# A change to a kernel

A Trainium2 kernel in Tile for eight cores. Each change is traced through the code before it is run; then its result is given, and at the end why.

## The inputs

From the reference program:

~~~python
kernel_name = 'mk_conv_preact_d4_conv_nhwc256_4b056c'
~~~

The reference program's inputs, by name, type and shape, before any split over the cores:

~~~text
x: bfloat16 [16, 64, 64, 256]
L0_conv_embeddings: bfloat16 [256, 1024]
L1_conv_Wf: bfloat16 [256, 32]
L1_conv_bf: bfloat16 [32]
L1_conv_Wg: bfloat16 [256, 32]
L1_conv_bg: bfloat16 [32]
L1_conv_Wh: bfloat16 [256, 256]
L1_conv_bh: bfloat16 [256]
L2_conv_w1: bfloat16 [256]
L2_conv_b1: bfloat16 [1]
L2_conv_w2: bfloat16 [256]
L2_conv_b2: bfloat16 [1]
L2_conv_w3: bfloat16 [256]
L2_conv_b3: bfloat16 [1]
L3_conv_w_qkv: bfloat16 [256, 384]
L3_conv_w_out: bfloat16 [128, 256]
L3_conv_b_out: bfloat16 [256]
L3_conv_gamma: bfloat16 [256]
L3_conv_beta: bfloat16 [256]
~~~

## The kernel

This version passes the check below.

~~~python
from concourse import bass, mybir
from concourse.libnrt import get_dma_mask_from_physical, logical_to_physical_core_id, PhysicalAddress, TRN2_NUM_CORES_PER_NODE
from concourse.masks import make_identity, make_block_diagonal
F32 = mybir.dt.float32
BF = mybir.dt.bfloat16
U32 = mybir.dt.uint32
ALU = mybir.AluOpType
ACT = mybir.ActivationFunctionType
AX = mybir.AxisListType
NSM = 2
NG = 8
NT = 4
NK = NG * NT
T = 512
C = 256
KC = 1024
GROUPS = [list(range(8))]
def input_shard_spec():
    return {"x": (("core_a", "core_b", "hbm"), None, None, None)}
def kernel(tc, ins, outs):
    nc = tc.nc
    V, S, G, PE = nc.vector, nc.scalar, nc.gpsimd, nc.tensor
    out = outs[0]
    with (
        tc.sbuf_pool(name="const", bufs=1) as cp,
        tc.sbuf_pool(name="work", bufs=2) as wp,
        tc.psum_pool(name="pss", bufs=2) as pss,
        tc.psum_pool(name="psm", bufs=3) as psm,
        tc.psum_pool(name="psf", bufs=1) as psf,
        tc.tile_pool(name="dram", bufs=1, space=bass.MemoryType.DRAM) as dp,
    ):
        def mm(shape, dt=F32):
            return psm.tile(shape, dt, name="mm", tag="mm")
        xs = []
        for s in range(NSM):
            xs.append([cp.tile([128, NT, C], BF, name=f"x{s}_{g}") for g in range(NG)])
        for s in range(NSM):
            xin = ins["x"][s].rearrange("a b c -> (a b) c").rearrange("(g t p) c -> g p t c", p=128, t=NT)
            for g in range(NG):
                nc.sync.dma_start(out=xs[s][g][:], in_=xin[g])
        ident = cp.tile([128, 128], BF, name="ident")
        make_identity(nc, ident[:])
        identf = cp.tile([128, 128], F32, name="identf")
        make_identity(nc, identf[:])
        onesf = cp.tile([128, 128], F32, name="onesf")
        V.memset(onesf[:], 1.0)
        onesb = cp.tile([128, 128], BF, name="onesb")
        V.memset(onesb[:], 1.0)
        halff = cp.tile([128, 128], F32, name="halff")
        V.memset(halff[:], -0.5)
        mhalf = cp.tile([128, 16], F32, name="mhalf")
        V.memset(mhalf[:], -0.5)
        bd8 = cp.tile([128, 128], F32, name="bd8")
        make_block_diagonal(nc, bd8[:], 8)
        bgrp = cp.tile([128, 128], F32, name="bgrp")
        V.tensor_scalar(bgrp[:], bd8[:], 1.0 / (8 * 4096), None, ALU.mult)
        bd32 = cp.tile([128, 128], F32, name="bd32")
        make_block_diagonal(nc, bd32[:], 32)
        bd32s = bd32[:].rearrange("p (h e) -> p h e", h=4)
        emb = cp.tile([128, 2, KC], BF, name="emb")
        nc.scalar.dma_start(out=emb[:], in_=ins["L0_conv_embeddings"].rearrange("(k p) n -> p k n", p=128))
        wfg = cp.tile([128, 2, 64], BF, name="wfg")
        wh0 = wp.tile([128, 2, C], BF, name="sc", bufs=2)
        w3 = cp.tile([128, 2, 3], BF, name="w3")
        wqkv = cp.tile([128, 2, 384], BF, name="wqkv")
        wout = cp.tile([128, C], BF, name="wout")
        bfg = cp.tile([64, 1], BF, name="bfg")
        bhb = cp.tile([128, C], BF, name="bhb")
        b3 = cp.tile([128, 3], BF, name="b3")
        gam = cp.tile([128, C], BF, name="gam")
        bet = cp.tile([128, C], BF, name="bet")
        brow0 = cp.tile([1, C], BF, name="brow0")
        with nc.allow_non_contiguous_dma(reason="small weight vectors"):
            q = nc.scalar
            q.dma_start(out=wfg[:, :, 0:32], in_=ins["L1_conv_Wf"].rearrange("(k p) n -> p k n", p=128))
            q.dma_start(out=wfg[:, :, 32:64], in_=ins["L1_conv_Wg"].rearrange("(k p) n -> p k n", p=128))
            q.dma_start(out=wh0[:], in_=ins["L1_conv_Wh"].rearrange("(k p) n -> p k n", p=128))
            q.dma_start(out=wqkv[:], in_=ins["L3_conv_w_qkv"].rearrange("(k p) n -> p k n", p=128))
            q.dma_start(out=wout[:], in_=ins["L3_conv_w_out"][:, :])
            for i in range(3):
                q.dma_start(out=w3[:, :, i:i + 1], in_=ins[f"L2_conv_w{i + 1}"].rearrange("(k p o) -> p k o", p=128, o=1))
                q.dma_start(out=b3[:, i:i + 1], in_=ins[f"L2_conv_b{i + 1}"].rearrange("(o n) -> o n", o=1).to_broadcast([128, 1]))
            q.dma_start(out=bfg[0:32, :], in_=ins["L1_conv_bf"].rearrange("(n o) -> n o", o=1))
            q.dma_start(out=bfg[32:64, :], in_=ins["L1_conv_bg"].rearrange("(n o) -> n o", o=1))
            for t, n in ((bhb, "L1_conv_bh"), (gam, "L3_conv_gamma"), (bet, "L3_conv_beta")):
                q.dma_start(out=t[:], in_=ins[n].rearrange("(o n) -> o n", o=1).to_broadcast([128, C]))
            q.dma_start(out=brow0[:], in_=ins["L3_conv_b_out"].rearrange("(o n) -> o n", o=1))
        nse = cp.tile([128, KC], F32, name="nse")
        for h in range(2):
            esq = wp.tile([128, 2, 512], F32, name="sc", bufs=2)
            V.tensor_tensor(esq[:], emb[:, :, h * 512:(h + 1) * 512], emb[:, :, h * 512:(h + 1) * 512], ALU.mult)
            ps = mm([128, 512])
            for ch in range(2):
                PE.matmul(ps[:], halff[:], esq[:, ch, :], start=ch == 0, stop=ch == 1)
            V.tensor_copy(nse[:, h * 512:(h + 1) * 512], ps[:])
        tab = dp.tile([KC, C], BF, name="tab")
        tabs = wp.tile([128, 8, C], BF, name="sc", bufs=2)
        for kb in range(8):
            ps = mm([128, C], BF)
            for ch in range(2):
                PE.transpose(ps[:, ch * 128:(ch + 1) * 128], emb[:, ch, kb * 128:(kb + 1) * 128], ident[:])
            S.copy(tabs[:, kb, :], ps[:])
        nc.sync.dma_start(out=tab[:, :].rearrange("(k p) c -> p k c", p=128), in_=tabs[:])
        wh = cp.tile([128, 2, C], BF, name="wh")
        V.tensor_scalar(wh[:], wh0[:], 0.5, None, ALU.mult)
        bh = cp.tile([128, 2, C], F32, name="bh")
        for i in range(2):
            V.tensor_scalar(bh[:, i, :], bhb[:], 0.5, None, ALU.mult)
        b3f = cp.tile([128, 3], F32, name="b3f")
        V.tensor_copy(b3f[:], b3[:])
        bfgf = cp.tile([64, 1], F32, name="bfgf")
        V.tensor_copy(bfgf[:], bfg[:])
        wcat = cp.tile([128, 2 * C], BF, name="wcat")
        wtmp = wp.tile([128, C], F32, name="sc", bufs=2)
        wmean = cp.tile([128, 1], F32, name="wmean")
        V.tensor_reduce(wmean[:], wout[:], AX.X, ALU.add)
        V.tensor_scalar(wmean[:], wmean[:], -1.0 / C, None, ALU.mult)
        V.tensor_scalar(wtmp[:], wout[:], wmean[:], None, ALU.add)
        V.tensor_copy(wcat[:, 0:C], wtmp[:])
        V.tensor_tensor(wcat[:, C:], wtmp[:], gam[:], ALU.mult)
        brow = cp.tile([1, 2 * C], BF, name="brow")
        btmp = cp.tile([1, C], F32, name="btmp")
        bmean = cp.tile([1, 1], F32, name="bmean")
        V.tensor_reduce(bmean[:], brow0[:], AX.X, ALU.add)
        V.tensor_scalar(bmean[:], bmean[:], -1.0 / C, None, ALU.mult)
        V.tensor_scalar(btmp[:], brow0[:], bmean[:], 0.25, ALU.add, ALU.mult)
        V.tensor_copy(brow[:, 0:C], btmp[:])
        V.tensor_tensor(brow[:, C:], btmp[:], gam[0:1, :], ALU.mult)
        attn = []
        zcol = []
        for i in range(2):
            a = cp.tile([128, NT, 128], BF, name=f"attn{i}")
            G.memset(a[:], 0.0)
            attn.append(a)
            a = cp.tile([128, NK, 128], BF, name=f"zcol{i}")
            V.memset(a[:], 0.0)
            zcol.append(a)
        vext = []
        for i in range(2):
            a = cp.tile([128, NT, 130], BF, name=f"vext{i}")
            V.memset(a[:, :, 128:130], 1.0)
            vext.append(a)
        def copy(eng, o, i):
            if eng == "v":
                V.tensor_copy(o, i)
            else:
                S.copy(o, i)
        def new_sg():
            return wp.tile([128, NG, 4], F32, name="sg", bufs=3)
        def square(xt, eng):
            sq = wp.tile([128, NT, C], BF, name="sq", bufs=2)
            if eng == "s":
                S.activation(sq[:], xt[:], ACT.Square)
            else:
                (V if eng == "v" else G).tensor_tensor(sq[:], xt[:], xt[:], ALU.mult)
            return sq
        def sums(sg, g, xt, sq, ceng="v"):
            st = mm([128, 2, 2])
            for k, src in enumerate((xt, sq)):
                for ch in range(2):
                    for t in range(NT):
                        PE.matmul(st[:, ch, k:k + 1], src[:, t, ch * 128:(ch + 1) * 128], onesb[:, 0:1],
                                  start=t == 0, stop=t == NT - 1)
            copy(ceng, sg[:, g, :], st[:].rearrange("p b c -> p (b c)"))
        def stat(sg, g, xt, eng, lag, ceng="v"):
            sq = square(xt, eng)
            for _ in range(lag):
                yield
            sums(sg, g, xt, sq, ceng)
            yield
        def stat_fin(d, key, sg):
            gp = mm([128, 4])
            for r in range(NG):
                PE.matmul(gp[:], bgrp[:], sg[:, r, :], start=r == 0, stop=r == NG - 1)
            mv = wp.tile([128, 2, 2], F32, name="mv", bufs=4)
            V.tensor_copy(mv[:].rearrange("p a b -> p (a b)"), gp[:])
            rs = wp.tile([128, 2], F32, name="rs", bufs=4)
            nm = wp.tile([128, 2], F32, name="nm", bufs=4)
            V.tensor_tensor(rs[:], mv[:, :, 0], mv[:, :, 0], ALU.mult)
            V.tensor_tensor(rs[:], mv[:, :, 1], rs[:], ALU.subtract)
            V.tensor_scalar(rs[:], rs[:], 0.0, 1e-5, ALU.max, ALU.add)
            G.tensor_tensor(rs[:], rs[:], mhalf[:, 0:2], ALU.pow)
            yield
            V.scalar_tensor_tensor(nm[:], mv[:, :, 0], -1.0, rs[:], ALU.mult, ALU.mult)
            d[key] = (rs, nm)
            yield
        def normT(xt, rn, eng, hold=None):
            rs, nm = rn
            ps = mm([128, 2, T], BF)
            for ch in range(2):
                for t in range(NT):
                    PE.transpose(ps[:, ch, t * 128:(t + 1) * 128], xt[:, t, ch * 128:(ch + 1) * 128], ident[:])
            if hold:
                u = wp.tile([128, 2, T], BF, name="uh", bufs=20)
            else:
                u = wp.tile([128, 2, T], BF, name="uT", bufs=2)
            for ch in range(2):
                if eng[ch] == "v":
                    V.tensor_scalar(u[:, ch, :], ps[:, ch, :], rs[:, ch:ch + 1], nm[:, ch:ch + 1], ALU.mult, ALU.add)
                else:
                    S.activation(u[:, ch, :], ps[:, ch, :], ACT.Identity, bias=nm[:, ch:ch + 1], scale=rs[:, ch:ch + 1])
            return u
        def l0_chunk(d, xt, g, wide, sq_eng, u_eng):
            if g == 0:
                d["u0"] = normT(xt[0], d["rn0"], u_eng)
                yield
            u = d["u0"]
            for t in range(NT):
                sc = wp.tile([128, KC], F32, name="sc", bufs=2)
                m = wp.tile([128, 2], F32, name="m", bufs=4)
                big = pss.tile([128, 2, T], F32, name="sp", tag="sp") if wide else None
                for h in range(2):
                    ps = big[:, h, :] if wide else mm([128, 512])[:]
                    for ch in range(2):
                        PE.matmul(ps, u[:, ch, t * 128:(t + 1) * 128], emb[:, ch, h * 512:(h + 1) * 512],
                                  start=ch == 0, stop=ch == 1)
                    if not wide:
                        V.tensor_tensor_reduce(sc[:, h * 512:(h + 1) * 512], ps, nse[:, h * 512:(h + 1) * 512], 1.0,
                                               -3.0e38 if h == 0 else m[:, 0:1], ALU.add, ALU.max, accum_out=m[:, h:h + 1])
                    if h == 0:
                        if t == 2 and g < NG - 1:
                            d["u0"] = normT(xt[g + 1], d["rn0"], u_eng)
                        if t == 1 and g > 0:
                            sums(d["s1"], g - 1, xt[g - 1], d["sq1"], "s" if wide else "v")
                    yield
                if wide:
                    V.tensor_tensor_reduce(sc[:], big[:].rearrange("p a b -> p (a b)"), nse[:], 1.0, -3.0e38,
                                           ALU.add, ALU.max, accum_out=m[:, 1:2])
                ix = wp.tile([128, 8], U32, name="ix", bufs=4)
                V.max_index(ix[:], m[:, 1:2].to_broadcast([128, 8]), sc[:])
                G.indirect_dma_start(out=xt[g][:, t, :], out_offset=None, in_=tab[:, :],
                                     in_offset=bass.IndirectOffsetOnAxis(ap=ix[:, 0:1], axis=0), compute_op=ALU.add)
                if t == 0 and g > 0:
                    d["sq1"] = square(xt[g - 1], sq_eng)
                yield
            if g == NG - 1:
                sq = square(xt[g], "s" if wide else sq_eng)
                yield
                yield
                sums(d["s1"], g, xt[g], sq)
                yield
        def l1_chunk(d, xt, g, wide, u_eng, sq_eng):
            u = normT(xt[g], d["rn1"], u_eng)
            yield
            fg = wp.tile([32, 2, T], BF, name="fg", bufs=2)
            ps = mm([64, T])
            for ch in range(2):
                PE.matmul(ps[:], wfg[:, ch, :], u[:, ch, :], start=ch == 0, stop=ch == 1)
            for k in range(2):
                S.activation(fg[:, k, :], ps[32 * k:32 * k + 32, :], ACT.Identity, bias=bfgf[32 * k:32 * k + 32, :])
            if not wide:
                yield
            h = wp.tile([128, NT, C], BF, name="h", bufs=3)
            big = pss.tile([128, NT, C], F32, name="sp", tag="sp") if wide else None
            for tp in range(2):
                ps = big[:, 2 * tp:2 * tp + 2, :] if wide else mm([128, 2, C])[:]
                for t in range(2):
                    for ch in range(2):
                        PE.matmul(ps[:, t, :], u[:, ch, (2 * tp + t) * 128:(2 * tp + t + 1) * 128], wh[:, ch, :],
                                  start=ch == 0, stop=ch == 1)
                if not wide:
                    V.tensor_tensor(h[:, 2 * tp:2 * tp + 2, :], ps, bh[:], ALU.add)
                    yield
            if wide:
                V.tensor_tensor(h[:], big[:], bh[:, 0:1, :].to_broadcast([128, NT, C]), ALU.add)
                yield
            sp = mm([128, NT, 64])
            for t in range(NT):
                for r in range(2):
                    o = t * 128 + r * 64
                    PE.matmul(sp[r * 64:(r + 1) * 64, t, :], fg[:, 1, o:o + 64], fg[:, 0, o:o + 64], start=True, stop=True)
            at = attn[g % 2]
            for r in range(2):
                sl = slice(r * 64, (r + 1) * 64)
                th = wp.tile([128, NT, 64], F32, name="th", bufs=2) if r == 0 else th
                S.activation(th[sl], sp[sl, :, :], ACT.Tanh, scale=0.5)
                G.tensor_scalar(at[sl, :, sl], th[sl], 1.0, None, ALU.add)
            yield
            big = pss.tile([128, NT, C], F32, name="sp", tag="sp") if wide else None
            for tp in range(2):
                ps = big[:, 2 * tp:2 * tp + 2, :] if wide else mm([128, 2, C])[:]
                for k in range(2):
                    t = 2 * tp + k
                    PE.matmul(ps[:, k, :], at[:, t, :], h[:, t, :], start=True, stop=True)
                if not wide:
                    V.tensor_tensor(xt[g][:, 2 * tp:2 * tp + 2, :], ps, xt[g][:, 2 * tp:2 * tp + 2, :], ALU.add)
                    yield
            if wide:
                V.tensor_tensor(xt[g][:], big[:], xt[g][:], ALU.add)
                yield
            yield from stat(d["s2"], g, xt[g], sq_eng, 1 if wide else 4)
        def pr_chunk(d, xt, g, u_eng):
            u = normT(xt[g], d["rn2"], u_eng, hold="u2")
            d["u2"].append(u)
            yield
            pp = mm([128, NT, 4])
            for t in range(NT):
                for ch in range(2):
                    PE.matmul(pp[:, t, 0:3], u[:, ch, t * 128:(t + 1) * 128], w3[:, ch, :], start=ch == 0, stop=ch == 1)
            V.tensor_tensor(d["av"][:, g * NT:(g + 1) * NT, :], pp[:, :, 0:3],
                            b3f[:].unsqueeze(1).to_broadcast([128, NT, 3]), ALU.add)
            yield
        def l2_prep(d, s):
            av = d["av"]
            gm = wp.tile([128, 2], F32, name="gm")
            V.tensor_reduce(gm[:, 0:1], av[:, :, 0], AX.X, ALU.max)
            V.tensor_reduce(gm[:, 1:2], av[:, :, 0], AX.X, ALU.min)
            V.tensor_scalar(gm[:, 1:2], gm[:, 1:2], -1.0, None, ALU.mult)
            ncl = zcol[0]
            V.memset(ncl[:, :, 6:9], 1.0)
            ra = wp.tile([128, NK, 1], F32, name="ra")
            a0 = av[:, :, 0:1]
            V.tensor_copy(ncl[:, :, 0:3], a0.to_broadcast([128, NK, 3]))
            V.tensor_tensor(ra[:], a0, ncl[:, :, 0:1], ALU.subtract)
            V.tensor_copy(ncl[:, :, 3:5], ra[:].to_broadcast([128, NK, 2]))
            V.tensor_tensor(ncl[:, :, 5:6], ra[:], ncl[:, :, 3:4], ALU.subtract)
            yield
            pt = mm([2, 128])
            PE.transpose(pt[:], gm[:], identf[:])
            g4 = wp.tile([2, 1], F32, name="g4")
            V.tensor_reduce(g4[:], pt[:], AX.X, ALU.max)
            d4 = wp.tile([2, 2], F32, name="d4")
            V.tensor_scalar(d4[:], identf[0:2, 0:2], g4[:], None, ALU.mult)
            nr = wp.tile([128, NK, 128], BF, name="nr")
            d["nr"] = nr
            for h in range(4):
                pn = mm([128, 8, 128], BF)
                for j in range(8):
                    PE.transpose(pn[:, j, :], ncl[:, 8 * h + j, :], ident[:])
                copy("sv"[h % 2], nr[:, 8 * h:8 * h + 8, :], pn[:])
                yield
            pb = mm([128, 2])
            PE.matmul(pb[:], onesf[0:2, :], d4[:], start=True, stop=True)
            ex = wp.tile([128, 2], F32, name="ex")
            V.tensor_copy(ex[:], pb[:])
            tcq = wp.tile([128, NK, 2], F32, name="tcq")
            V.tensor_copy(tcq[:, :, 0], av[:, :, 1])
            pm = wp.tile([128, NK], F32, name="pm")
            V.tensor_scalar(pm[:], av[:, :, 1], ex[:, 0:1], -1.0, ALU.mult, ALU.mult)
            V.scalar_tensor_tensor(tcq[:, :, 1], av[:, :, 1], ex[:, 1:2], pm[:], ALU.mult, ALU.min)
            mcl = zcol[1]
            mc6 = mcl[:, :, 0:12].rearrange("p n (k j) -> p n k j", j=6)
            rt = wp.tile([128, NK, 2], F32, name="rt")
            V.tensor_copy(mc6[:, :, :, 0], tcq[:])
            V.tensor_tensor(rt[:], tcq[:], mc6[:, :, :, 0], ALU.subtract)
            V.tensor_copy(mc6[:, :, :, 1], rt[:])
            V.tensor_tensor(mc6[:, :, :, 2], rt[:], mc6[:, :, :, 1], ALU.subtract)
            V.tensor_copy(mcl[:, :, 3:5], mcl[:, :, 0:2])
            V.tensor_copy(mcl[:, :, 5:6], mcl[:, :, 0:1])
            xc = wp.tile([128, NK, 4], BF, name="xc")
            V.tensor_copy(xc[:, :, 0:1], av[:, :, 2:3])
            V.tensor_tensor(xc[:, :, 1:2], av[:, :, 2:3], xc[:, :, 0:1], ALU.subtract)
            V.memset(xc[:, :, 2:4], 1.0)
            d["xc"] = xc
            yield
            d["mr"] = []
            for g in range(NG):
                pq = mm([128, T], BF)
                for t in range(NT):
                    PE.transpose(pq[:, t * 128:(t + 1) * 128], mcl[:, g * NT + t, :], ident[:])
                mr = wp.tile([128, T], BF, name="mr", bufs=11)
                copy("vs"[g % 2] if s == 0 else "v", mr[:], pq[:])
                d["mr"].append(mr)
                if g == 0 or s == 1:
                    yield
            yield
        def l2_sim(d, g, i):
            sp = pss.tile([128, 2, T], F32, name="sp", tag="sp")
            j, jj = divmod(i, 2)
            for k in range(2):
                q = 2 * jj + k
                PE.matmul(sp[:, k, :], d["nr"][:, NT * j + q, :], d["mr"][g][:], start=True, stop=True)
            return sp
        def l2_exp(sp):
            e = wp.tile([128, 2, T], BF, name="e", bufs=3)
            S.activation(e[:], sp[:], ACT.Exp)
            return e
        def l2_red(d, fp, e, i):
            j, jj = divmod(i, 2)
            for k in range(2):
                q = 2 * jj + k
                for mb in range(NT):
                    first = i == 0 and k == 0 and mb == 0
                    last = i == 15 and k == 1 and mb == NT - 1
                    PE.matmul(fp[:, mb, 0:3], e[:, k, mb * 128:(mb + 1) * 128], d["xc"][:, NT * j + q, 0:3],
                              start=first, stop=last, skip_group_check=True)
        def l2_tail(d, xt, u, g, fs):
            nu = wp.tile([128, NT], F32, name="nu")
            V.tensor_tensor(nu[:], fs[:, :, 0], fs[:, :, 1], ALU.add)
            V.reciprocal(fs[:, :, 2], fs[:, :, 2])
            V.tensor_tensor(nu[:], nu[:], fs[:, :, 2], ALU.mult)
            yield
            gt = wp.tile([128, NT], F32, name="gt")
            S.activation(gt[:], nu[:], ACT.Tanh, scale=0.5)
            yield
            V.tensor_scalar(gt[:], gt[:], 0.5, 0.5, ALU.mult, ALU.add)
            for tp in range(2):
                ps = mm([128, 2, C])
                for k in range(2):
                    t = 2 * tp + k
                    for ch in range(2):
                        PE.matmul(ps[:, k, ch * 128:(ch + 1) * 128], u[:, ch, t * 128:(t + 1) * 128], ident[:],
                                  start=True, stop=True)
                for k in range(2):
                    t = 2 * tp + k
                    V.scalar_tensor_tensor(xt[:, t, :], ps[:, k, :], gt[:, t:t + 1], xt[:, t, :], ALU.mult, ALU.add)
                yield
            yield from stat(d["s3"], g, xt, "g", 6)
        def p1_chunk(d, xt, g, u_eng):
            u = normT(xt[g], d["rn3"], u_eng, hold="u3")
            d["u3"].append(u)
            G.tensor_tensor(xt[g][:], xt[g][:], bet[:].unsqueeze(1).to_broadcast([128, NT, C]), ALU.add)
            yield
            kt = mm([128, T])
            for ch in range(2):
                PE.matmul(kt[:], wqkv[:, ch, 128:256], u[:, ch, :], start=ch == 0, stop=ch == 1)
            V.tensor_reduce(d["kmx"][:, g:g + 1], kt[:], AX.X, ALU.max)
            yield
        def kfin(d):
            km = wp.tile([128, 1], BF, name="km")
            V.tensor_reduce(km[:], d["kmx"][:], AX.X, ALU.max)
            kf = wp.tile([128, 1], F32, name="kf")
            V.tensor_copy(kf[:], km[:])
            nd = wp.tile([128, 128], BF, name="nd")
            V.tensor_scalar(nd[:], ident[:], kf[:], -1.0, ALU.mult, ALU.mult)
            d["nd"] = nd
            yield
        def p2_chunk(d, g, ve_eng, qt_eng, wide):
            u, nd, acc = d["u3"][g], d["nd"], d["acc"]
            qp = mm([128, NT * 4, 32])
            for t in range(NT):
                for ch in range(2):
                    PE.matmul(qp[:, 4 * t:4 * t + 4, :], u[:, ch, t * 128:(t + 1) * 128], wqkv[:, ch, 0:128], start=ch == 0, stop=ch == 1)
            qm = wp.tile([128, NT * 4, 1], F32, name="qm")
            V.tensor_reduce(qm[:, :, 0], qp[:], AX.X, ALU.max)
            qd = wp.tile([128, NT * 4, 32], F32, name="qd")
            V.tensor_tensor(qd[:], qp[:], qm[:].to_broadcast([128, NT * 4, 32]), ALU.subtract)
            yield
            kp = mm([128, NT, 128])
            for t in range(NT):
                for ch in range(2):
                    PE.matmul(kp[:, t, :], u[:, ch, t * 128:(t + 1) * 128], wqkv[:, ch, 128:256], start=ch == 0, stop=False)
                PE.matmul(kp[:, t, :], onesb[:], nd[:], start=False, stop=True)
            qe = wp.tile([128, NT * 4, 32], BF, name="qe")
            S.activation(qe[:], qd[:], ACT.Exp)
            ke = wp.tile([128, NT, 128], BF, name="ke")
            S.activation(ke[:], kp[:], ACT.Exp)
            yield
            vp = mm([128, NT, 128])
            for t in range(NT):
                for ch in range(2):
                    PE.matmul(vp[:, t, :], u[:, ch, t * 128:(t + 1) * 128], wqkv[:, ch, 256:384], start=ch == 0, stop=ch == 1)
            ve = vext[g % 2]
            copy(ve_eng, ve[:, :, 0:128], vp[:])
            qs = wp.tile([128, NT * 4, 1], F32, name="qs")
            V.tensor_reduce(qs[:, :, 0], qe[:], AX.X, ALU.add)
            V.reciprocal(qs[:], qs[:])
            qn = wp.tile([128, NT * 4, 32], BF, name="qn")
            G.tensor_tensor(qn[:], qe[:], qs[:].to_broadcast([128, NT * 4, 32]), ALU.mult)
            yield
            cx = mm([128, 129])
            for t in range(NT):
                PE.matmul(cx[:], ke[:, t, :], ve[:, t, 0:129], start=t == 0, stop=t == NT - 1)
            if g == 0:
                V.tensor_copy(acc[:], cx[:])
            else:
                V.tensor_tensor(acc[:], cx[:], acc[:], ALU.add)
            yield
            pq = mm([128, T], BF)
            qf = qn[:].rearrange("p (t h) d -> p t (h d)", t=NT)
            for t in range(NT):
                PE.transpose(pq[:, t * 128:(t + 1) * 128], qf[:, t, :], ident[:])
            qt = wp.tile([128, T], BF, name="qt", bufs=NG)
            copy(qt_eng, qt[:], pq[:])
            d["qt"].append(qt)
            yield
        def l3_mat(d):
            acc = d["acc"]
            rk = wp.tile([128, 1], F32, name="rk")
            V.reciprocal(rk[:], acc[:, 128:129])
            c1 = wp.tile([128, 128], F32, name="c1")
            V.tensor_scalar(c1[:], acc[:, 0:128], rk[:], 32.0 ** -0.5, ALU.mult, ALU.mult)
            cb = wp.tile([128, 128], BF, name="cb")
            V.tensor_tensor(cb[:], c1[:], bd32[:], ALU.mult)
            yield
            pt = mm([128, 128], BF)
            PE.transpose(pt[:], cb[:], ident[:])
            ct = wp.tile([128, 128], BF, name="ct")
            V.tensor_copy(ct[:], pt[:])
            yield
            pm = mm([128, 2 * C])
            PE.matmul(pm[:], ct[:], wcat[:], start=True, stop=False)
            PE.matmul(pm[:], onesb[0:1, :], brow[:], start=False, stop=True)
            ms = wp.tile([128, 2 * C], BF, name="ms")
            V.tensor_copy(ms[:], pm[:])
            d["ms"] = ms
            yield
        def p3_chunk(d, xt, s, g, wide):
            qt, ms = d["qt"][g], d["ms"]
            mva = wp.tile([128, NT, 2], F32, name="mva")
            for tp in range(2):
                ps = mm([128, 2, C])
                for k in range(2):
                    t = 2 * tp + k
                    PE.matmul(ps[:, k, :], qt[:, t * 128:(t + 1) * 128], ms[:, 0:C], start=True, stop=True)
                for k in range(2):
                    t = 2 * tp + k
                    bs = wp.tile([128, 6], F32, name="bs", bufs=4)
                    V.bn_stats(bs[:], ps[:, k, :])
                    V.bn_aggr(mva[:, t, :], bs[:])
                if not wide:
                    yield
            rl = wp.tile([128, NT], F32, name="rl", bufs=3)
            V.tensor_scalar(rl[:], mva[:, :, 1], 1e-3, None, ALU.add)
            G.tensor_tensor(rl[:], rl[:], mhalf[:, 0:NT], ALU.pow)
            yield
            big = pss.tile([128, NT, C], F32, name="sp", tag="sp") if wide else None
            for tp in range(2):
                ps = big[:, 2 * tp:2 * tp + 2, :] if wide else mm([128, 2, C])[:]
                for k in range(2):
                    t = 2 * tp + k
                    PE.matmul(ps[:, k, :], qt[:, t * 128:(t + 1) * 128], ms[:, C:], start=True, stop=True)
                for k in range(2):
                    t = 2 * tp + k
                    V.scalar_tensor_tensor(xt[g][:, t, :], ps[:, k, :], rl[:, t:t + 1], xt[g][:, t, :], ALU.mult, ALU.add)
                if not wide:
                    yield
            yield
            send(s, g, xt[g][:].rearrange("p t c -> p (t c)"))
            yield
        def send(s, g, ot):
            st = [wp.tile([128, NT * C], BF, name="uh", bufs=20) for _ in range(7)]
            with tc.collective(replica_groups=GROUPS, shared_outs=[t[:] for t in st], sems=1, stream="o", alternate_barrier_sems=True) as cc:
                (recv,) = cc.sems
                for arm in tc.SwitchCoreId([mybir.EngineType.Pool]):
                    r = arm.logical % 8
                    first = (arm.logical - r) % TRN2_NUM_CORES_PER_NODE
                    phys = [logical_to_physical_core_id(first + i, arm.node_id_4, trn_type="TRN2") for i in range(8)]
                    pa = PhysicalAddress.from_phys(phys[0])
                    if r != 0:
                        cc.remote_dma(st[r - 1][:], ot, remote_sem=recv, pid=pa.pnc, routing_id=arm.pa.rid,
                                      dma_engine_mask=get_dma_mask_from_physical(phys[r], phys[0]))
                    else:
                        inc = sum(bin(get_dma_mask_from_physical(p, phys[0])).count("1") for p in phys[1:])
                        cc.wait_entry_barrier(synchronizes=[t[:] for t in st])
                        cc.wait_inc(recv, inc, acquire=[t[:] for t in st])
            with tc.If(nc.sync.partition_id() == 0):
                for r in range(8):
                    dst = out[NSM * r + s].rearrange("a b c -> (a b) c").rearrange("(g t p) c -> g p t c", p=128, t=NT)[g]
                    src = ot if r == 0 else st[r - 1][:]
                    nc.sync.dma_start(out=dst, in_=src.rearrange("p (t c) -> p t c", c=C))
        def stagger(gens, lag):
            gens = list(gens)
            live, nxt, wait = [], 0, 0
            while live or nxt < len(gens):
                if nxt < len(gens) and wait <= 0:
                    live.append(gens[nxt])
                    nxt += 1
                    wait = lag
                wait -= 1
                for x in list(live):
                    try:
                        next(x)
                    except StopIteration:
                        live.remove(x)
                yield
        def front(s, d, fast):
            xt = xs[s]
            d["s1"], d["s2"] = new_sg(), new_sg()
            d["u2"] = []
            d["av"] = wp.tile([128, NK, 3], F32, name="av")
            for g in range(NG):
                yield from l0_chunk(d, xt, g, fast, "g", "ss" if fast else "vv")
            yield from stat_fin(d, "rn1", d["s1"])
            yield from stagger([l1_chunk(d, xt, g, fast, "ss", "s" if fast else "g") for g in range(NG)], 1 if fast else 5)
            yield from stat_fin(d, "rn2", d["s2"])
            yield from stagger([pr_chunk(d, xt, g, "vs") for g in range(NG)], 1)
            yield from l2_prep(d, s)
        def s0(s, d, eng):
            sg = new_sg()
            yield from stagger([stat(sg, g, xs[s][g], eng[g % len(eng)], 1) for g in range(NG)], 1)
            yield from stat_fin(d, "rn0", sg)
        def mid(s, d):
            d["s3"] = new_sg()
            sims, es, tails = {}, {}, []
            total = NG * 16
            fp = None
            for i in range(total + 2):
                if i == 0:
                    sims[0] = l2_sim(d, 0, 0)
                if i + 1 < total:
                    sims[i + 1] = l2_sim(d, *divmod(i + 1, 16))
                if i < total:
                    es[i] = l2_exp(sims.pop(i))
                k = i - 1
                if 0 <= k < total:
                    g, n = divmod(k, 16)
                    if n == 0:
                        fp = psf.tile([128, NT, 4], F32, name="fp", tag="fp")
                    l2_red(d, fp, es.pop(k), n)
                    if n == 15:
                        fs = wp.tile([128, NT, 3], F32, name="fs")
                        V.tensor_copy(fs[:], fp[:, :, 0:3])
                        tails.append(l2_tail(d, xs[s][g], d["u2"][g], g, fs))
                for x in list(tails):
                    try:
                        next(x)
                    except StopIteration:
                        tails.remove(x)
                yield
            while tails:
                for x in list(tails):
                    try:
                        next(x)
                    except StopIteration:
                        tails.remove(x)
                yield
            yield from stat_fin(d, "rn3", d["s3"])
        def back(s, d, wide):
            xt = xs[s]
            d["u3"], d["qt"] = [], []
            d["kmx"] = wp.tile([128, NG], F32, name="kmx")
            d["acc"] = wp.tile([128, 129], F32, name="acc")
            yield from stagger([p1_chunk(d, xt, g, "ss" if wide else "vv") for g in range(NG)], 1)
            yield from kfin(d)
            e = "s" if wide else "v"
            yield from stagger([p2_chunk(d, g, e, e, wide) for g in range(NG)], 2 if wide else 3)
            yield from l3_mat(d)
            yield from stagger([p3_chunk(d, xt, s, g, wide) for g in range(NG)], 1 if wide else 4)
        def run(gen):
            for _ in gen:
                pass
        def weave(main, n_main, fill, n_fill):
            a = b = 0
            fill_live = True
            for _ in main:
                a += 1
                while fill_live and b * n_main < a * n_fill:
                    try:
                        next(fill)
                        b += 1
                    except StopIteration:
                        fill_live = False
            run(fill)
            print("weave", a, b)
        ET = mybir.EngineType
        with tc.manual_schedule(engines={ET.PE, ET.Activation, ET.DVE, ET.Pool}):
            da, db = {}, {}
            run(s0(0, da, "vs"))
            side = s0(1, db, "g")
            for n, _ in enumerate(front(0, da, True)):
                if n > 100:
                    next(side, None)
            run(side)
            weave(mid(0, da), 140, front(1, db, False), 130)
            weave(mid(1, db), 140, back(0, da, False), 75)
            run(back(1, db, True))
~~~

## The check

Each version is built for the chip and then run in the instruction-level simulator with its race detector on. The run must end, and the outputs must be finite and agree with the reference within bounds. A version can fail by a data race, a semaphore race, a deadlock, NaN or inf, wrong values, a read of memory that it has not written, or a refusal by the build. The simulator fills memory that was never written with NaN and refuses most reads of bytes that still belong to an earlier tile. Tile gives a tile its slot at its first write; tiles of one tag take their slots in the order in which the code first writes them, while other ready work may be reordered; a deadlock over slots is found when the kernel is built. The race detector takes semaphore waits and drains, with what follows from them, as order. Queue order serves between TensorE's matmuls and transposes, except in the row-tile case below; on another engine it does not order a compute instruction's write after an earlier compute instruction's read, whatever the distance. It also counts as data races, when nothing orders them, two engines on one PSUM bank and 32-partition quadrant, reads included; two matmuls from different row tiles of one tiling mode into one bank and quadrant; and two Pool instructions in which different Q7 cores both read or both write the same 16 partitions, the cores being counted from each operand's start partition. A wait on an engine's compute instruction covers its earlier compute instructions. Most reads of SBUF or PSUM bytes last written under another tensor's name are refused, padding included.

## Change 1, to the kernel above

~~~diff
--- before.py
+++ after.py
@@ -14,6 +14,7 @@
 T = 512
 C = 256
 KC = 1024
+WARM = 48
 GROUPS = [list(range(8))]
 def input_shard_spec():
     return {"x": (("core_a", "core_b", "hbm"), None, None, None)}
@@ -40,12 +41,37 @@
                 nc.sync.dma_start(out=xs[s][g][:], in_=xin[g])
         ident = cp.tile([128, 128], BF, name="ident")
         make_identity(nc, ident[:])
+        onesb = cp.tile([128, 128], BF, name="onesb")
+        V.memset(onesb[:], 1.0)
+        def copy(eng, o, i):
+            if eng == "v":
+                V.tensor_copy(o, i)
+            else:
+                S.copy(o, i)
+        def new_sg():
+            return wp.tile([128, NG, 4], F32, name="sg", bufs=3)
+        def square(xt, eng):
+            sq = wp.tile([128, NT, C], BF, name="sq", bufs=2)
+            if eng == "s":
+                S.activation(sq[:], xt[:], ACT.Square)
+            else:
+                (V if eng == "v" else G).tensor_tensor(sq[:], xt[:], xt[:], ALU.mult)
+            return sq
+        def sums(sg, g, xt, sq, ceng="v"):
+            st = mm([128, 2, 2, WARM])
+            for k, src in enumerate((xt, sq)):
+                for ch in range(2):
+                    for t in range(NT):
+                        PE.matmul(st[:, ch, k, :], src[:, t, ch * 128:(ch + 1) * 128], onesb[:, 0:WARM],
+                                  start=t == 0, stop=t == NT - 1)
+            copy(ceng, sg[:, g, :], st[:, :, :, 0:1].rearrange("p b c o -> p (b c o)"))
+        sg0 = new_sg()
+        for g in range(NG):
+            sums(sg0, g, xs[0][g], square(xs[0][g], "vs"[g % 2]))
         identf = cp.tile([128, 128], F32, name="identf")
         make_identity(nc, identf[:])
         onesf = cp.tile([128, 128], F32, name="onesf")
         V.memset(onesf[:], 1.0)
-        onesb = cp.tile([128, 128], BF, name="onesb")
-        V.memset(onesb[:], 1.0)
         halff = cp.tile([128, 128], F32, name="halff")
         V.memset(halff[:], -0.5)
         mhalf = cp.tile([128, 16], F32, name="mhalf")
@@ -60,7 +86,7 @@
         emb = cp.tile([128, 2, KC], BF, name="emb")
         nc.scalar.dma_start(out=emb[:], in_=ins["L0_conv_embeddings"].rearrange("(k p) n -> p k n", p=128))
         wfg = cp.tile([128, 2, 64], BF, name="wfg")
-        wh0 = wp.tile([128, 2, C], BF, name="sc", bufs=2)
+        wh0 = wp.tile([128, 2, C], BF, name="sc", bufs=3)
         w3 = cp.tile([128, 2, 3], BF, name="w3")
         wqkv = cp.tile([128, 2, 384], BF, name="wqkv")
         wout = cp.tile([128, C], BF, name="wout")
@@ -87,14 +113,14 @@
             q.dma_start(out=brow0[:], in_=ins["L3_conv_b_out"].rearrange("(o n) -> o n", o=1))
         nse = cp.tile([128, KC], F32, name="nse")
         for h in range(2):
-            esq = wp.tile([128, 2, 512], F32, name="sc", bufs=2)
+            esq = wp.tile([128, 2, 512], F32, name="sc", bufs=3)
             V.tensor_tensor(esq[:], emb[:, :, h * 512:(h + 1) * 512], emb[:, :, h * 512:(h + 1) * 512], ALU.mult)
             ps = mm([128, 512])
             for ch in range(2):
                 PE.matmul(ps[:], halff[:], esq[:, ch, :], start=ch == 0, stop=ch == 1)
             V.tensor_copy(nse[:, h * 512:(h + 1) * 512], ps[:])
         tab = dp.tile([KC, C], BF, name="tab")
-        tabs = wp.tile([128, 8, C], BF, name="sc", bufs=2)
+        tabs = wp.tile([128, 8, C], BF, name="sc", bufs=3)
         for kb in range(8):
             ps = mm([128, C], BF)
             for ch in range(2):
@@ -111,7 +137,7 @@
         bfgf = cp.tile([64, 1], F32, name="bfgf")
         V.tensor_copy(bfgf[:], bfg[:])
         wcat = cp.tile([128, 2 * C], BF, name="wcat")
-        wtmp = wp.tile([128, C], F32, name="sc", bufs=2)
+        wtmp = wp.tile([128, C], F32, name="sc", bufs=3)
         wmean = cp.tile([128, 1], F32, name="wmean")
         V.tensor_reduce(wmean[:], wout[:], AX.X, ALU.add)
         V.tensor_scalar(wmean[:], wmean[:], -1.0 / C, None, ALU.mult)
@@ -133,35 +159,13 @@
             G.memset(a[:], 0.0)
             attn.append(a)
             a = cp.tile([128, NK, 128], BF, name=f"zcol{i}")
-            V.memset(a[:], 0.0)
+            G.memset(a[:], 0.0)
             zcol.append(a)
         vext = []
         for i in range(2):
             a = cp.tile([128, NT, 130], BF, name=f"vext{i}")
             V.memset(a[:, :, 128:130], 1.0)
             vext.append(a)
-        def copy(eng, o, i):
-            if eng == "v":
-                V.tensor_copy(o, i)
-            else:
-                S.copy(o, i)
-        def new_sg():
-            return wp.tile([128, NG, 4], F32, name="sg", bufs=3)
-        def square(xt, eng):
-            sq = wp.tile([128, NT, C], BF, name="sq", bufs=2)
-            if eng == "s":
-                S.activation(sq[:], xt[:], ACT.Square)
-            else:
-                (V if eng == "v" else G).tensor_tensor(sq[:], xt[:], xt[:], ALU.mult)
-            return sq
-        def sums(sg, g, xt, sq, ceng="v"):
-            st = mm([128, 2, 2])
-            for k, src in enumerate((xt, sq)):
-                for ch in range(2):
-                    for t in range(NT):
-                        PE.matmul(st[:, ch, k:k + 1], src[:, t, ch * 128:(ch + 1) * 128], onesb[:, 0:1],
-                                  start=t == 0, stop=t == NT - 1)
-            copy(ceng, sg[:, g, :], st[:].rearrange("p b c -> p (b c)"))
         def stat(sg, g, xt, eng, lag, ceng="v"):
             sq = square(xt, eng)
             for _ in range(lag):
@@ -170,8 +174,9 @@
             yield
         def stat_fin(d, key, sg):
             gp = mm([128, 4])
-            for r in range(NG):
-                PE.matmul(gp[:], bgrp[:], sg[:, r, :], start=r == 0, stop=r == NG - 1)
+            sf = wp.tile([128, 4], F32, name="sf")
+            V.tensor_reduce(sf[:], sg[:].rearrange("p g k -> p k g"), AX.X, ALU.add)
+            PE.matmul(gp[:], bgrp[:], sf[:], start=True, stop=True)
             mv = wp.tile([128, 2, 2], F32, name="mv", bufs=4)
             V.tensor_copy(mv[:].rearrange("p a b -> p (a b)"), gp[:])
             rs = wp.tile([128, 2], F32, name="rs", bufs=4)
@@ -191,7 +196,7 @@
                 for t in range(NT):
                     PE.transpose(ps[:, ch, t * 128:(t + 1) * 128], xt[:, t, ch * 128:(ch + 1) * 128], ident[:])
             if hold:
-                u = wp.tile([128, 2, T], BF, name="uh", bufs=20)
+                u = wp.tile([128, 2, T], BF, name="uh", bufs=19)
             else:
                 u = wp.tile([128, 2, T], BF, name="uT", bufs=2)
             for ch in range(2):
@@ -200,13 +205,20 @@
                 else:
                     S.activation(u[:, ch, :], ps[:, ch, :], ACT.Identity, bias=nm[:, ch:ch + 1], scale=rs[:, ch:ch + 1])
             return u
+        def l0_index(d):
+            if "pend" in d:
+                xt, t, m, sc = d.pop("pend")
+                ix = wp.tile([128, 8], U32, name="ix", bufs=4)
+                V.max_index(ix[:], m[:, 1:2].to_broadcast([128, 8]), sc[:])
+                G.indirect_dma_start(out=xt[:, t, :], out_offset=None, in_=tab[:, :],
+                                     in_offset=bass.IndirectOffsetOnAxis(ap=ix[:, 0:1], axis=0), compute_op=ALU.add)
         def l0_chunk(d, xt, g, wide, sq_eng, u_eng):
             if g == 0:
                 d["u0"] = normT(xt[0], d["rn0"], u_eng)
                 yield
             u = d["u0"]
             for t in range(NT):
-                sc = wp.tile([128, KC], F32, name="sc", bufs=2)
+                sc = wp.tile([128, KC], F32, name="sc", bufs=3)
                 m = wp.tile([128, 2], F32, name="m", bufs=4)
                 big = pss.tile([128, 2, T], F32, name="sp", tag="sp") if wide else None
                 for h in range(2):
@@ -218,22 +230,23 @@
                         V.tensor_tensor_reduce(sc[:, h * 512:(h + 1) * 512], ps, nse[:, h * 512:(h + 1) * 512], 1.0,
                                                -3.0e38 if h == 0 else m[:, 0:1], ALU.add, ALU.max, accum_out=m[:, h:h + 1])
                     if h == 0:
-                        if t == 2 and g < NG - 1:
+                        if t == 1 and g < NG - 1:
                             d["u0"] = normT(xt[g + 1], d["rn0"], u_eng)
-                        if t == 1 and g > 0:
+                        if t == 3 and g > 0:
                             sums(d["s1"], g - 1, xt[g - 1], d["sq1"], "s" if wide else "v")
                     yield
                 if wide:
                     V.tensor_tensor_reduce(sc[:], big[:].rearrange("p a b -> p (a b)"), nse[:], 1.0, -3.0e38,
                                            ALU.add, ALU.max, accum_out=m[:, 1:2])
-                ix = wp.tile([128, 8], U32, name="ix", bufs=4)
-                V.max_index(ix[:], m[:, 1:2].to_broadcast([128, 8]), sc[:])
-                G.indirect_dma_start(out=xt[g][:, t, :], out_offset=None, in_=tab[:, :],
-                                     in_offset=bass.IndirectOffsetOnAxis(ap=ix[:, 0:1], axis=0), compute_op=ALU.add)
-                if t == 0 and g > 0:
+                l0_index(d)
+                d["pend"] = (xt[g], t, m, sc)
+                if t == 2 and g > 0:
                     d["sq1"] = square(xt[g - 1], sq_eng)
                 yield
             if g == NG - 1:
+                l0_index(d)
+                yield
+                yield
                 sq = square(xt[g], "s" if wide else sq_eng)
                 yield
                 yield
@@ -347,11 +360,13 @@
             V.tensor_tensor(mc6[:, :, :, 2], rt[:], mc6[:, :, :, 1], ALU.subtract)
             V.tensor_copy(mcl[:, :, 3:5], mcl[:, :, 0:2])
             V.tensor_copy(mcl[:, :, 5:6], mcl[:, :, 0:1])
-            xc = wp.tile([128, NK, 4], BF, name="xc")
+            xcf = wp.tile([128, NK * 4 + WARM], BF, name="xc")
+            xc = xcf[:, 0:NK * 4].rearrange("p (n k) -> p n k", k=4)
+            V.memset(xcf[:, NK * 4:], 0.0)
             V.tensor_copy(xc[:, :, 0:1], av[:, :, 2:3])
             V.tensor_tensor(xc[:, :, 1:2], av[:, :, 2:3], xc[:, :, 0:1], ALU.subtract)
             V.memset(xc[:, :, 2:4], 1.0)
-            d["xc"] = xc
+            d["xc"] = xcf
             yield
             d["mr"] = []
             for g in range(NG):
@@ -382,7 +397,7 @@
                 for mb in range(NT):
                     first = i == 0 and k == 0 and mb == 0
                     last = i == 15 and k == 1 and mb == NT - 1
-                    PE.matmul(fp[:, mb, 0:3], e[:, k, mb * 128:(mb + 1) * 128], d["xc"][:, NT * j + q, 0:3],
+                    PE.matmul(fp[:, mb, :], e[:, k, mb * 128:(mb + 1) * 128], d["xc"][:, 4 * (NT * j + q):4 * (NT * j + q) + WARM],
                               start=first, stop=last, skip_group_check=True)
         def l2_tail(d, xt, u, g, fs):
             nu = wp.tile([128, NT], F32, name="nu")
@@ -495,9 +510,9 @@
             V.tensor_copy(ms[:], pm[:])
             d["ms"] = ms
             yield
-        def p3_chunk(d, xt, s, g, wide):
+        def p3_var(d, g, wide):
             qt, ms = d["qt"][g], d["ms"]
-            mva = wp.tile([128, NT, 2], F32, name="mva")
+            mva = wp.tile([128, NT, 2], F32, name="mva", bufs=4)
             for tp in range(2):
                 ps = mm([128, 2, C])
                 for k in range(2):
@@ -508,12 +523,14 @@
                     bs = wp.tile([128, 6], F32, name="bs", bufs=4)
                     V.bn_stats(bs[:], ps[:, k, :])
                     V.bn_aggr(mva[:, t, :], bs[:])
-                if not wide:
-                    yield
-            rl = wp.tile([128, NT], F32, name="rl", bufs=3)
+                yield
+            rl = wp.tile([128, NT], F32, name="rl", bufs=NG + 1)
             V.tensor_scalar(rl[:], mva[:, :, 1], 1e-3, None, ALU.add)
             G.tensor_tensor(rl[:], rl[:], mhalf[:, 0:NT], ALU.pow)
-            yield
+            d["rl"].append(rl)
+            yield
+        def p3_out(d, xt, s, g, wide):
+            qt, ms, rl = d["qt"][g], d["ms"], d["rl"][g]
             big = pss.tile([128, NT, C], F32, name="sp", tag="sp") if wide else None
             for tp in range(2):
                 ps = big[:, 2 * tp:2 * tp + 2, :] if wide else mm([128, 2, C])[:]
@@ -522,14 +539,19 @@
                     PE.matmul(ps[:, k, :], qt[:, t * 128:(t + 1) * 128], ms[:, C:], start=True, stop=True)
                 for k in range(2):
                     t = 2 * tp + k
-                    V.scalar_tensor_tensor(xt[g][:, t, :], ps[:, k, :], rl[:, t:t + 1], xt[g][:, t, :], ALU.mult, ALU.add)
+                    if wide and k == 0:
+                        y = wp.tile([128, C], BF, name="y", bufs=3)
+                        S.activation(y[:], ps[:, k, :], ACT.Copy, scale=rl[:, t:t + 1])
+                        V.tensor_tensor(xt[g][:, t, :], y[:], xt[g][:, t, :], ALU.add)
+                    else:
+                        V.scalar_tensor_tensor(xt[g][:, t, :], ps[:, k, :], rl[:, t:t + 1], xt[g][:, t, :], ALU.mult, ALU.add)
                 if not wide:
                     yield
             yield
             send(s, g, xt[g][:].rearrange("p t c -> p (t c)"))
             yield
         def send(s, g, ot):
-            st = [wp.tile([128, NT * C], BF, name="uh", bufs=20) for _ in range(7)]
+            st = [wp.tile([128, NT * C], BF, name="uh", bufs=19) for _ in range(7)]
             with tc.collective(replica_groups=GROUPS, shared_outs=[t[:] for t in st], sems=1, stream="o", alternate_barrier_sems=True) as cc:
                 (recv,) = cc.sems
                 for arm in tc.SwitchCoreId([mybir.EngineType.Pool]):
@@ -558,7 +580,7 @@
                     nxt += 1
                     wait = lag
                 wait -= 1
-                for x in list(live):
+                for x in live[::-1]:
                     try:
                         next(x)
                     except StopIteration:
@@ -596,7 +618,7 @@
                 if 0 <= k < total:
                     g, n = divmod(k, 16)
                     if n == 0:
-                        fp = psf.tile([128, NT, 4], F32, name="fp", tag="fp")
+                        fp = psf.tile([128, NT, WARM], F32, name="fp", tag="fp")
                     l2_red(d, fp, es.pop(k), n)
                     if n == 15:
                         fs = wp.tile([128, NT, 3], F32, name="fs")
@@ -621,12 +643,14 @@
             d["u3"], d["qt"] = [], []
             d["kmx"] = wp.tile([128, NG], F32, name="kmx")
             d["acc"] = wp.tile([128, 129], F32, name="acc")
-            yield from stagger([p1_chunk(d, xt, g, "ss" if wide else "vv") for g in range(NG)], 1)
+            yield from stagger([p1_chunk(d, xt, g, "vs" if wide else "vv") for g in range(NG)], 1)
             yield from kfin(d)
             e = "s" if wide else "v"
             yield from stagger([p2_chunk(d, g, e, e, wide) for g in range(NG)], 2 if wide else 3)
             yield from l3_mat(d)
-            yield from stagger([p3_chunk(d, xt, s, g, wide) for g in range(NG)], 1 if wide else 4)
+            d["rl"] = []
+            yield from stagger([p3_var(d, g, wide) for g in range(NG)], 1 if wide else 3)
+            yield from stagger([p3_out(d, xt, s, g, wide) for g in range(NG)], 1 if wide else 4)
         def run(gen):
             for _ in gen:
                 pass
@@ -646,10 +670,10 @@
         ET = mybir.EngineType
         with tc.manual_schedule(engines={ET.PE, ET.Activation, ET.DVE, ET.Pool}):
             da, db = {}, {}
-            run(s0(0, da, "vs"))
+            run(stat_fin(da, "rn0", sg0))
             side = s0(1, db, "g")
             for n, _ in enumerate(front(0, da, True)):
-                if n > 100:
+                if n > 104:
                     next(side, None)
             run(side)
             weave(mid(0, da), 140, front(1, db, False), 130)
~~~

### Trace

1. Hunks in order.
 - `WARM = 48`; `onesb`, `copy`, `new_sg`, `square`, `sums` move to the top. `st` grows to [128,2,2,48] in `mm`, and `sg0` is filled during setup.
 - Tag `sc` goes from 2 to 3 slots, `uh` from 20 to 19. The `zcol` memsets move to Pool.
 - `stat_fin` reduces into the new `sf`, then uses one matmul.
 - `l0_index` delays index and gather by one `t`; `normT`, `square` and `sums` shift.
 - `xcf` is [128,176]; `fp` is [128,4,48].
 - `p3_chunk` splits into `p3_var` and `p3_out`, with new `y`, `mva` bufs 4 and `rl` bufs 9.
 - `stagger` walks `live[::-1]`. `back` uses "vs" in p1, and the side work starts at n > 104.

2. `sums`. 2·2·48·4 = 768 bytes, inside one bank. Each of the four (k,ch) groups runs t=0..3 to the end before the next start. A later start clears bits, not data, as the Trainium skill's PSUM page states, so finished sums stay. `st[:, :, :, 0:1]` has steps 96, 48 and a size-1 dim; b and c merge to step 48, count 4, matching `sg[:, g, :]`. Whether the rearrange helper folds the unit dim is builder behaviour; the layout is expressible. `onesb` is memset before first use.

3. `sg` order: `sg0`, s1 of core half 0, then the side tile and s2. Three slots: the fourth needs `sg0`, whose only reader is `stat_fin(da,"rn0")`, long before. `sf` is fully written by the reduce (p k g, axis X gives [128,4], fp32) before the matmul, and `bgrp` is written in setup. This closes.

4. Does the delayed gather let `square` or `normT` see wrong `xt`? Chunk g, t=0: the reduce into sc(0), then the index of (g-1, t=3). At t=1 h=0 `normT(xt[g+1])` is emitted; its gathers begin only in chunk g+1 at t=1, so it sees the raw input. At t=2 `square(xt[g-1])` follows all four gathers of g-1; `sums` comes at t=3. For g=7, `l0_index` runs, two yields, then `square`. Live `sc` tiles: t-1 and t, against 3 slots; `m` has 4. `uT`: u(g) and u(g+1), two slots, u(g-1) finished. Values are right.

5. Yield count: 1+8·12+5 = 102, plus `stat_fin` 2 = 104 (n=0..103). n=104 is the first l1 step, and the side starts at 105, after l0's last `sq`.

6. Does reversal deadlock the wide l1 at lag 1? The step order is normT(k), h(k-1), attn(k-2), out(k-3), square(k-4), sums(k-5). `uT` needs k and k-1: 2 slots. `fg` needs k-1 and k-2: 2. `h` needs k-1, k-2, k-3: 3. `attn` writes parity k-2 while k-3 is read: different buffers. For `sq`, square(k-4) finds sq(k-5) and the side's tile live, so both slots are full. The ScalarE write waits for sums(k-5) on PE. That PE work needs sq(k-5), already written, and the PE instructions ahead of it need only ScalarE work ahead of square(k-4). The side's Pool square waits for the side's earlier sums, next on PE, which needs an already written tile. No cycle across the queues.

7. Narrow l1 at lag 5: square on call 8, sums on call 12; chunk k+1 is then on call 7, so one `sq` is live there. `l2_tail` holds one more (calls 5 to 11 in a 16-step period). Two slots suffice. p2 wide at lag 2 pairs calls 1,3,5 and 2,4: `vext` parity is safe, `ke` and `qn` need 2. Appends to `u2`, `u3`, `qt` and `rl` each occur at one fixed call, so order stays g=0..7.

8. `l2_red`. Index n=31 reads 124..172 of 176 columns. Columns 0..127 are written by the copy, the subtract and a memset, 128..175 by `V.memset(xcf[:, NK * 4:], 0.0)`, all under one tile. `fp` is 4·48·4 = 768 bytes. One start clears the bank; mb=1..3 overwrite at first touch, then accumulate. Columns 3..47 hold finite extras; `fs` copies only 0:3, whose operands match the old ones.

9. `p3_out`, wide. `big` is 4096 bytes, two banks; t=0 and t=1 share one. Can ScalarE's read of `ps[:, 0, :]` meet VectorE's of `ps[:, 1, :]`? The VectorE add of `y` sits between and waits for that activation; the second VectorE read follows that wait, and a wait covers the activation's completion. `y` is written whole first. Copy with a per-partition scale fits the skill's `func(scale * in + bias)` with pointer scale. p1's "vs" puts two engines on one bank of one tile, a same-bank pair that Tile orders.

10. `rl`: 8 per half, 9 slots; the second half starts after the first half's `p3_out` was emitted. `mva` has 3 live in 4. The pow on Pool keeps start partition 0, and `zcol` memsets also start at 0, before VectorE's tracked writes.

11. `uh` at 19: u2b 8 plus u3a 8 = 16. Sends come at fill step about 67, near the end of mid(1); u3a is then released by p2, leaving 11 or more for 7. In back(1), 8+7 = 15.

12. Space, bytes per partition with small tiles padded to 32.
 - const: xs 32768, constants 3648, weights 8544, derived 10368, attn/zcol/vext 20544: 75872.
 - work, large: sc 12288, uh 38912, sq 4096, uT 4096, fg 4096, h 6144, th 2048, nr 16384, mr 11264, e 6144, qd 4096, qe/ke/qn 6144, qt 8192, ms 2048, c1/cb/ct 2048, nd 512, y 1536: 130048. Small tags: about 6750.
 - Total about 212670, against about 212,800 (about 208 KiB). It fits, by under 200 bytes; dropping `uh` to 19 is what makes room.

13. PSUM: 4+3+1 = 8 banks, unchanged.

14. Weighing: no fault is certain. The riskiest new access is the split PSUM read in `p3_out`, closed by `V.tensor_tensor(xt[g][:, t, :], y[:], ...)` between the two reads. Residual risk is the thin SBUF margin and the unit-dim rearrange. The forecast is a pass.

Verdict before the run: it passes the check (chance of passing: 82 in 100).

### Result

The version passed the check.

## Why change 1 passed

A near version deadlocked:

~~~text
concourse.bass_interp.DeadlockException: Deadlock detected!
Tile mm_14263 (needed by I-14264, InstMatmult from kernel.py::520) is waiting for a slot of tag 'mm' (without tag= or offset=, a tile's tag is its name) of pool 'psm' (bufs=3); all of that tag's slots are held by mm_14232, mm_14241, mm_14254.
Tile mva_14231 (needed by I-14237, InstBNStatsAggregate from kernel.py::525) is waiting for a slot of tag 'mva' (without tag= or offset=, a tile's tag is its name) of pool 'work' (bufs=2); all of that tag's slots are held by mva_14202, mva_14212.
If the tiles on a line above must be live at the same time, raise bufs= for their tag or give some of them another tag.
[cut]
~~~

From that version to this one:

~~~diff
--- before.py
+++ after.py
@@ -513,5 +513,5 @@
         def p3_var(d, g, wide):
             qt, ms = d["qt"][g], d["ms"]
-            mva = wp.tile([128, NT, 2], F32, name="mva")
+            mva = wp.tile([128, NT, 2], F32, name="mva", bufs=4)
             for tp in range(2):
                 ps = mm([128, 2, C])
~~~

The place that decides is the split of `p3_chunk`. In `p3_var` the first call writes `mva` at `V.bn_aggr(mva[:, t, :], bs[:])`, the second fills the rest, and the third reads it into `rl`. With lag 1 and `for x in live[::-1]`, each round runs chunk k's first call, then k-1's second, then k-2's third. So `mva(k)` is first written while `mva(k-1)` and `mva(k-2)` are still live: three slots are needed, and `bufs=4` supplies them.

The near version differs only in that argument and takes the pool default, `bufs=2`. There `bn_aggr` of chunk k waits for the slot of chunk k-2, whose last reader, `V.tensor_scalar(rl[:], mva[:, :, 1], ...)`, stands behind it in the same VectorE order. The message shows this: `mva_14231`, needed by I-14237, finds `mva_14202` and `mva_14212` holding both slots. The full `mm` tag follows: its three tiles likely wait for `bn_stats` reads queued behind that stop. The round is likely that of `back(1, db, True)`, since at lag 3 the previous chunk has read its `mva` before the next starts.

The rule comes from the code and the message. Tile finds this while building.

On a chip. No chip run of this version is shown, and a pass in the simulator leaves that open.

The trace in hindsight. The forecast was right. Step 10 decided it with "`mva` has 3 live in 4", a correct count, but it did not derive the count from the reversed walk, and step 14 ranked the PSUM read in `p3_out` above it. Two small numbers are false. Step 8's "reads 124..172 of 176 columns": the slice `124:172` ends at column 171. Step 11's "fill step about 67": p1 takes 10 steps, `kfin` 1, p2 27, `l3_mat` 3 and `p3_var` 25, 66 in all, and `send` is the fourth call of `p3_out`, so the first send is at step 70. Neither alters a conclusion. The space total recounts to 212672 bytes. The result settles both doubts of step 14, the SBUF margin and the unit-dim rearrange, for this build.

To carry over. When a change reverses the order in which staggered generators are stepped, recount each tile's live copies with the newest writer placed before the oldest reader on the same engine, and compare with `bufs`, the pool default included.
